# A change to a kernel

A Trainium2 kernel in Tile. Each change is traced through the code before it is run; then its result is given, and at the end why.

## The inputs

The reference program's inputs, by name, type and shape:

~~~text
x: float32 [3125, 256]
src: int32 [53125]
dst: int32 [53125]
edge_weight: float32 [53125]
L0_gnn_W0: float32 [128, 256]
L0_gnn_b0: float32 [128]
L0_gnn_W1: float32 [128, 128]
L0_gnn_b1: float32 [128]
L0_mix_wq: float32 [256, 256]
L0_mix_wk: float32 [256, 256]
L0_mix_wv: float32 [256, 256]
L0_mix_wo: float32 [256, 256]
L0_mix_bo: float32 [256]
L0_mix_ln_k_g: float32 [64]
L0_mix_ln_k_b: float32 [64]
L0_mix_ln_v_g: float32 [64]
L0_mix_ln_v_b: float32 [64]
L0_ffn_gate_w: float32 [256, 8]
L0_ffn_gate_b: float32 [8]
L0_ffn_w1: float32 [8, 256, 1024]
L0_ffn_b1: float32 [8, 1024]
L0_ffn_w2: float32 [8, 1024, 256]
L0_ffn_b2: float32 [8, 256]
~~~

## The kernel

This version passes the check below. Parts that the changes do not touch are left out, as marked.

~~~python
from contextlib import ExitStack
import concourse.bass as bass
import concourse.tile as tile
from concourse import mybir
from concourse.masks import make_identity
from concourse._compat import with_exitstack
FP = mybir.dt.float32
BF = mybir.dt.bfloat16
I32 = mybir.dt.int32
AF = mybir.ActivationFunctionType
ALU = mybir.AluOpType
AX = mybir.AxisListType
PSUM = bass.MemoryType.PSUM
P = 128
N = 3125
D = 256
HD = 128
NE = 53125
NT = 25
NP = NT * P
LAST = N - (NT - 1) * P
SW = 512
STRIPS = [(0, 4), (4, 4), (8, 4), (12, 4), (16, 4), (20, 3), (23, 2)]
EL = 125
EK = NE // EL
# ... lines 26 to 29 left out
NG = N // GR
GC = 125
NC = NG // GC
SLOT = 128
# ... lines 34 to 40 left out
CAP = 489
HALF = 2 * P
BIG = 4
LOW = 208
OUTER = BIG * (HALF // P + -(-(CAP - HALF) // P)) + (NEXP - BIG) * -(-LOW // P)
F = 1024
FC = F // P
XROWS = NEXP * CAP
AHEAD = 15
FILL = 3
EARLY_AT = 3
EARLY = 2
FAR = 1 << 20
# ... lines 54 to 59 stand in the diff
def gps_layer(ctx: ExitStack, tc: tile.TileContext, a: dict, out: bass.AP):
    nc = tc.nc
    adj = nc.dram_tensor("adj", [NP * NP + EW * P, 1], FP, kind="Internal").ap()
    keys = nc.dram_tensor("keys", [NE], FP, kind="Internal").ap()
    xbuf = nc.dram_tensor("xbuf", [XROWS, XW], FP, kind="Internal").ap()
    adj_rows = adj[0 : NP * NP].rearrange("(c r) one -> c (r one)", r=NP)
    const = ctx.enter_context(tc.tile_pool(name="const", bufs=1))
    keep = ctx.enter_context(tc.tile_pool(name="keep", bufs=1))
    small = ctx.enter_context(tc.tile_pool(name="small", bufs=3))
    ps_acc = ctx.enter_context(tc.tile_pool(name="ps_acc", bufs=2, space=PSUM))
    ps_mm = ctx.enter_context(tc.tile_pool(name="ps_mm", bufs=2, space=PSUM))
    def acc(side):
        return ps_acc.tile([P, SW], FP, tag=f"acc{side % 2}", name=f"acc{side % 2}")
    mm_pools = [ps_mm]
    held = {}
    def mm():
        mm_pools.append(mm_pools.pop(0))
        return mm_pools[-1].tile([P, SW], FP, tag="mm", name="mm")
# ... lines 78 to 81 left out
    def load_tiles(queue, dst, src, t0, t1):
# ... lines 83 to 87 left out
        if t1 == NT:
            queue.dma_start(dst[:LAST, NT - 1, :], src[(NT - 1) * P : N, :])
    def inv_sqrt(dst, var, nt):
        v = small.tile([P, 4], FP, tag="nv", name="nv")[:, :nt]
        h = small.tile([P, 4], I32, tag="nh", name="nh")[:, :nt]
        t = small.tile([P, 4], FP, tag="nt", name="nt")[:, :nt]
        nc.vector.tensor_scalar(v, var, EPS, None, op0=ALU.add)
        nc.vector.tensor_scalar(h, v.bitcast(I32), 1, None, op0=ALU.arith_shift_right)
        nc.vector.tensor_scalar(
            dst.bitcast(I32), h, -1.0, float(0x5F3759DF), op0=ALU.mult, op1=ALU.add
        )
        for _ in range(3):
            nc.vector.scalar_tensor_tensor(t, dst, -0.5, dst, op0=ALU.mult, op1=ALU.mult)
            nc.vector.tensor_tensor(t, t, v, ALU.mult)
            nc.vector.scalar_tensor_tensor(dst, t, 1.5, dst, op0=ALU.add, op1=ALU.mult)
    def softmax(dst, src, nt, w):
# ... lines 104 to 110 left out
        nc.vector.tensor_reduce(sm[:, :nt], dst, AX.X, ALU.add)
        nc.vector.reciprocal(sm[:, :nt], sm[:, :nt])
        nc.vector.tensor_tensor(
            dst, dst, sm[:, :nt, None].to_broadcast([P, nt, w]), ALU.mult
        )
    def general():
        with ExitStack() as ph:
            build = ph.enter_context(tc.tile_pool(name="g_build", bufs=1))
            wide = ph.enter_context(tc.tile_pool(name="g_wide", bufs=4))
            junk = ph.enter_context(tc.tile_pool(name="g_junk", bufs=2))
            win = ph.enter_context(tc.tile_pool(name="g_win", bufs=4))
            zero = build.tile([P, NP], FP)
            nc.vector.memset(zero, 0.0)
            def key_of(dst, t_src, t_dst):
                ri = build.tile([EL, EK], I32, tag="ri", name="ri")
                ci = build.tile([EL, EK], I32, tag="ci", name="ci")
# ... lines 127 to 132 left out
                nc.vector.scalar_tensor_tensor(
                    dst, cf, float(NP), rf, op0=ALU.mult, op1=ALU.add
# ... lines 135 to 140 left out
            di = build.tile([EL, EK], I32)
# ... lines 142 to 152 left out
            sums = build.tile([EL, EK], FP)
# ... lines 154 to 159 left out
            def window(w):
# ... lines 161 to 165 left out
                for j in range(EW):
# ... lines 167 to 170 left out
                    nc.vector.scalar_tensor_tensor(
                        jk[:, :n], kb[:EL, :n], key, vb[:EL, :n], op0=ALU.is_equal, op1=ALU.mult,
                        accum_out=sums[:, k : k + 1],
# ... lines 174 to 185 left out
                for k in range(w * EW, (w + 1) * EW):
                    sc = nc.gpsimd.indirect_dma_start(
                        out=adj,
                        out_offset=bass.IndirectOffsetOnAxis(ap=idx[:, k : k + 1], axis=0),
                        in_=sums[:, k : k + 1],
                        in_offset=None,
                        compute_op=ALU.add,
                    )
                    if k > w * EW:
                        tc.declare_no_dep(
                            sc.ins, group=f"window{w}", reason="cells of a window are distinct"
                        )
                    tc.add_to_no_dep_group(f"window{w}", sc.ins)
            for w in range(NWIN):
                window(w)
    CH = 5
    def load_part(pool, s, q, by=CH):
        t0, nt = STRIPS[s]
        c0, w = t0 * P, min(nt * P, N - t0 * P)
        at = pool.tile([P, CH, SW], FP, tag="at", name="at")
        r0, full = q * CH * P, min(CH, (N - q * CH * P) // P)
        for i in range(0, full, by):
            n = min(by, full - i)
            r = r0 + i * P
            nc.sync.dma_start(
                at[:, i : i + n, :w],
                adj_rows[r : r + n * P, c0 : c0 + w].rearrange("(c p) r -> p c r", p=P),
            )
        if full < CH:
            nc.sync.dma_start(at[:LAST, full, :w], adj_rows[r0 + full * P : N, c0 : c0 + w])
        return at
    def multiply(ps, stationary, s, c, a_rows):
        t0, nt = STRIPS[s]
        w = min(nt * P, N - t0 * P)
# ... lines 220 to 225 left out
    def load_constants():
# ... lines 227 to 238 left out
        ones = const.tile([P, P], FP)
        nc.vector.memset(ones, 1.0)
        ln = const.tile([P, 4, 64], FP)
        for i, name in enumerate(("ln_k_g", "ln_v_g", "ln_k_b", "ln_v_b")):
# ... lines 243 to 246 left out
        ri = const.tile([P, P], I32)
        nc.gpsimd.iota(ri, pattern=[[1, P]], base=0, channel_multiplier=-1)
        upto = const.tile([P, P], FP)
        nc.vector.tensor_scalar(upto, ri, 0.0, None, op0=ALU.is_ge)
        pi = const.tile([P, NEXP], I32)
# ... lines 252 to 254 left out
        qi = const.tile([1, NEXP], I32)
        nc.gpsimd.iota(qi, pattern=[[CAP, NEXP]], base=-1, channel_multiplier=0)
        run = const.tile([P, NT + 1, NEXP], FP)
        tok = const.tile([P, NT], I32)
        nc.gpsimd.iota(tok, pattern=[[P, NT]], base=0, channel_multiplier=1)
        s_idx = const.tile([P, NT], I32)
        ki = const.tile([1, NEXP], I32)
        nc.gpsimd.iota(
            ki, pattern=[[-8 * CAP - 1, NEXP]], base=8 + NEXP - 1, channel_multiplier=0
# ... lines 264 to 266 left out
        held.update(
            w0T=w0T, w1T=w1T, b0=b0, b1=b1, gate_b=gate_b, gate_c=gate_c, gate_m=gate_m, g_lo=g_lo, ones=ones, upto=upto,
            rev=rev, qi=qi, run=run, tok=tok, s_idx=s_idx, key_base=key_base, ln=ln,
        )
        def finish():
            pm = mm()
            for d in range(2):
                nc.tensor.matmul(
                    pm[:, :NEXP], ones, gate_w[:, d, :], start=(d == 0), stop=(d == 1)
                )
            yield
            nc.vector.tensor_scalar(gate_m, pm[:, :NEXP], 1.0 / D, None, op0=ALU.mult)
            nc.vector.tensor_tensor(
# ... lines 280 to 285 stand in the diff
    def layer(net, runs):
        xa = keep.tile([P, NT, D], FP, tag="xa", name="xa")
        xn = keep.tile([P, NT, D], FP, tag="xn", name="xn")
        def xn_block(c, d):
            return xn[:, c, d * P : (d + 1) * P]
        def load_x(queue, t0, t1):
            if t1 == NT:
                nc.vector.memset(xa[:, NT - 1, :], 0.0)
            load_tiles(queue, xa, a["x"], t0, t1)
        mid = {}
        def norm_a(s):
# ... lines 297 to 303 left out
            nc.scalar.activation(rs, mv[:, :, 1], AF.Sqrt, bias=eps_t, scale=1.0)
            mid[s] = mv, rs
        def norm_b(s):
# ... lines 307 to 310 left out
            nc.vector.scalar_tensor_tensor(
                nmr, mv[:, :, 0], -1.0, rs, op0=ALU.mult, op1=ALU.mult
            )
            for j in range(nt):
                nc.scalar.activation(
                    xn[:, t0 + j, :], xa[:, t0 + j, :], AF.Identity, bias=nmr[:, j : j + 1],
                    scale=rs[:, j : j + 1],
                )
        def norm_c(s):
            t0, nt = STRIPS[s]
            mid[s] = [mm() for d in range(2)]
            for d, pt in enumerate(mid[s]):
# ... lines 323 to 326 left out
        def norm_d(s):
            t0, nt = STRIPS[s]
            for d, pt in enumerate(mid.pop(s)):
                nc.scalar.copy(xnT[:, d, t0 * P : (t0 + nt) * P], pt[:, : nt * P])
        att_scope = net.enter_context(ExitStack())
        xt_pool = att_scope.enter_context(tc.tile_pool(name="xt_pool", bufs=1, side="right"))
# ... lines 333 to 336 left out
        def from_runs():
            ph = net.enter_context(ExitStack())
            build = ph.enter_context(tc.tile_pool(name="build", bufs=1))
            prep = ph.enter_context(tc.tile_pool(name="prep", bufs=2))
            ps_b = ph.enter_context(tc.tile_pool(name="ps_b", bufs=2, space=PSUM))
            seek = ph.enter_context(tc.tile_pool(name="seek", bufs=1))
            early = ExitStack()
            find = early.enter_context(tc.tile_pool(name="find", bufs=1))
            tab_i = find.tile([EL, EK + 1], I32)
# ... lines 346 to 350 left out
            fi = find.tile([P, 1], I32)
            nc.gpsimd.iota(fi, pattern=[[0, 1]], base=0, channel_multiplier=EK)
            ti = find.tile([P, NG], I32)
            nc.gpsimd.iota(ti, pattern=[[GR, NG]], base=0, channel_multiplier=0)
            gi = find.tile([P, NC], I32)
            nc.gpsimd.iota(gi, pattern=[[GR * GC, NC]], base=0, channel_multiplier=GR)
            si = find.tile([P, P], I32)
# ... lines 358 to 369 left out
            for g in (slice(0, GC), slice(GC, NG)):
                nc.vector.tensor_scalar(
                    part[:, g], thr[:EL, g], tab[:, EK : EK + 1], None, op0=ALU.is_le
                )
                nc.vector.scalar_tensor_tensor(
                    part[:, g], thr[:EL, g], tab[:, 0:1], part[:, g], op0=ALU.is_gt, op1=ALU.mult
                )
            start = build.tile([GC, NC], FP)
            start_i = build.tile([GC, NC], I32)
            lt = seek.tile([GC, EK], FP)
            def search(c):
                one = slice(c, c + 1)
                p = mm()
# ... lines 383 to 385 left out
                nc.vector.scalar_tensor_tensor(
                    lt, p[:GC, :EK], g_thr[:GC, one],
                    held["ones"][:GC, 0:1].to_broadcast([GC, EK]), op0=ALU.is_lt,
                    op1=ALU.mult, accum_out=start[:, one],
                )
                nc.vector.tensor_tensor(start[:, one], start[:, one], p[:GC, EK + 1 :][:, :1], ALU.add)
                nc.vector.tensor_scalar(
                    start_i[:, one], start[:, one], float(NE - SLOT), 0.0, op0=ALU.min, op1=ALU.max
# ... lines 394 to 401 left out
            def gather(c):
                q = prep.tile([GC, 4, SLOT], FP, tag="q", name="q")
                ends = prep.tile([GC, 2, SLOT], I32, tag="ends", name="ends")
                for dst, of in (
                    (ends[:, 0, :], sources), (ends[:, 1, :], targets), (q[:, 3, :], weights)
                ):
                    nc.gpsimd.indirect_dma_start(
                        out=dst,
                        out_offset=None,
                        in_=of,
                        in_offset=bass.IndirectOffsetOnAxis(ap=start_i[:, c : c + 1], axis=0),
                    )
                return q, ends
            turned_c = set()
            def turn_ends(c, q, ends):
                turned_c.add(c)
                cut = prep.tile([GC, 2, SLOT], I32, tag="cut", name="cut")
                nc.vector.tensor_scalar(
                    cut[:, 0, :], ends[:, 0, :], 7, None, op0=ALU.arith_shift_right
                )
                nc.vector.tensor_scalar(
                    cut[:, 1, :], ends[:, 0, :], 127, None, op0=ALU.bitwise_and
                )
                nc.vector.tensor_copy(q[:, 1:3, :], cut)
                nc.vector.tensor_tensor(
                    q[:, 0, :], ends[:, 1, :], g_thr[:GC, c : c + 1].to_broadcast([GC, SLOT]),
                    ALU.subtract,
                )
            def turn_some(c, q, dst, *which):
                pt = mm()
                for i, of in enumerate(which):
                    nc.tensor.transpose(
                        pt[:, i * GC : (i + 1) * GC], q[:, of, :], ident[:GC, :GC]
# ... lines 435 to 439 left out
            def count(c, q):
                hit = prep.tile([GC, SLOT], FP, tag="hit", name="hit")
                nc.vector.tensor_scalar(hit, q[:, 0, :], float(GR) - 0.5, None, op0=ALU.is_lt)
                nc.vector.scalar_tensor_tensor(
                    hit, q[:, 0, :], -0.5, hit, op0=ALU.is_gt, op1=ALU.mult,
                    accum_out=matched[:, c : c + 1],
# ... lines 446 to 448 left out
            for c, piece in enumerate(X_PIECES):
                search(c)
                fetched.append(gather(c))
                load_x(nc.gpsimd, *piece)
            search(2)
            turn_ends(0, *fetched[0])
            turn_some(0, fetched[0][0], edge_h, 1, 2)
            turn_some(0, fetched[0][0], edge, 0, 3)
            sel = ph.enter_context(tc.tile_pool(name="sel", bufs=3))
            spread = ph.enter_context(tc.tile_pool(name="spread", bufs=2))
# ... lines 459 to 465 stand in the diff
            def of_pairs(i, g0, ng, n=CA):
                m = max(1, ng // 2)
                k = ng // m
                two = edge_h[:, i, g0 : g0 + ng].rearrange("p (i j) -> p i j", j=k)
                return two[:, :, None, :].to_broadcast([P, m, n, k])
            def selections(b, nb):
                g0 = b * GB
                ng = min(nb * GB, NG - g0)
# ... lines 474 to 487 left out
                nc.vector.tensor_tensor(in_row, in_row, val.to_broadcast([P, ng, GR]), ALU.mult)
# ... lines 489 to 493 left out
            def prepare(b):
# ... lines 495 to 503 left out
                if b not in some:
                    selections(b, {0: 1, 1: 2}.get(b, 3) if b < last else 1)
                in_row, in_blk = some.pop(b)
                lhs = sel.tile([P, GB, GR, CA], FP, tag="lhs", name="lhs")[:, :ng]
                for j in range(k):
                    nc.vector.tensor_tensor(
                        lhs[:, j::k], in_row[:, j::k, :, None].to_broadcast([P, m, GR, CA]),
                        in_blk[:, :, None, :, j].to_broadcast([P, m, GR, CA]), ALU.mult,
                    )
                made[b] = lhs, cells
            def widen(b):
                lhs, cells = made[b]
                ng = lhs.shape[1]
# ... lines 517 to 525 left out
            def batch(b):
                g0 = b * GB
                ng = min(GB, NG - g0)
                lhs, rhs = made.pop(b)
                st = stage.tile([P, GB, P], FP, tag="st", name="st_rows")
                for j0 in range(0, ng, 4):
                    nj = min(4, ng - j0)
                    p = ps_b.tile([P, SW], FP, tag="b", name="b") if j0 % 8 else acc(1)
# ... lines 534 to 538 left out
                    nc.scalar.copy(
                        st[:GP, j0 : j0 + nj, :],
                        p[:GP, : nj * P].rearrange("p (g b) -> p g b", b=P),
                    )
                    if j0 == 0 and b < last:
                        widen(b + 1)
                rows = adj[g0 * GP * P : (g0 + ng) * GP * P, :].rearrange(
                    "(g p b) one -> p g (b one)", p=GP, b=P
                )
# ... lines 548 to 554 stand in the diff
                return at
            todo = [(0, c) for c in range(NT)]
            more = [(1, c) for c in range(AHEAD)]
            ready, ready_1 = [], []
            sums = {0: ps_0}
            prepare(0)
            widen(0)
            count(0, fetched[0][0])
            fetched.append(gather(2))
            def ask(todo=todo, ready=ready, tag="a0"):
                s, c = todo.pop(0)
                ready.append((s, c, load_rows(s, c, tag), tag))
            def take():
                s, c, rows, tag = ready.pop(0)
                multiply(sums[s], xn_block, s, c, rows)
                return tag
            for b in range(last + 1):
# ... lines 572 to 574 left out
                normed = 0 <= s < len(STRIPS)
                if turned:
                    turn_ends(c, *fetched[c])
                if normed and step == 0:
                    norm_a(s)
                if normed and step == 1:
                    norm_b(s)
                if normed and step == 3:
                    norm_c(s)
                if b in (22, 23):
                    next(finish, None)
                if b == 24:
                    load_w_kv()
                if b < last:
                    prepare(b + 1)
                batch(b)
                if normed and step == 3:
                    norm_d(s)
                if turned:
                    q, _ = fetched[c]
                    turn_some(c, q, edge_h, 1, 2)
                    turn_some(c, q, edge, 0, 3)
                    count(c, q)
                    if c > 1 and c + 2 < NC:
                        fetched.append(gather(c + 2))
                if b in (4, 6):
                    search(1 + b // 2)
                if b == 4:
# ... lines 603 to 609 stand in the diff
            sums[1] = [acc(1) for _ in range(2)]
            todo[:0] = more
            ready += ready_1
            while ready:
                tag = take()
                if todo:
                    ask(tag=tag)
            total = mm()
            nc.tensor.matmul(total[:1, :NC], held["ones"][:GC, 0:1], matched, start=True, stop=True)
            found = build.tile([1, 1], FP)
            nc.vector.tensor_reduce(found, total[:1, :NC], AX.X, ALU.add)
            held["found"] = keep.tile([1, 1], FP, tag="found", name="all_found")
            nc.vector.tensor_scalar(held["found"], found, float(NE), None, op0=ALU.is_equal)
            ph.close()
            return sums
        sums = {}
        if runs:
            with tc.manual_schedule():
                sums = from_runs()
# ... lines 629 to 637 left out
        gnn = net.enter_context(ExitStack())
        zpool = gnn.enter_context(tc.tile_pool(name="zpool", bufs=2))
        parts = gnn.enter_context(ExitStack())
        apool = parts.enter_context(tc.tile_pool(name="apool", bufs=5))
# ... lines 642 to 644 left out
        nc.vector.memset(hT[:, :, N:], 0.0)
        def to_hT(s, ps):
            t0, nt = STRIPS[s]
            c0, w = t0 * P, min(nt * P, N - t0 * P)
            nc.vector.tensor_copy(hT[:, 0, c0 : c0 + w], ps[0][:, :w])
            nc.scalar.copy(hT[:, 1, c0 : c0 + w], ps[1][:, :w])
        if runs:
            to_hT(0, sums[0])
        w0T, w1T, b0, b1, gate_b, gate_c, gate_m, g_lo, ones = (
            held[x]
            for x in ("w0T", "w1T", "b0", "b1", "gate_b", "gate_c", "gate_m", "g_lo", "ones")
        )
        upto, rev, qi, run, tok, s_idx, key_base = (
            held[x] for x in ("upto", "rev", "qi", "run", "tok", "s_idx", "key_base")
        )
        ln = held["ln"]
        nc.vector.memset(run[:, 0, :], 0.0)
        nc.vector.tensor_copy(run[:1, 0, :], qi)
        g_pool = att_scope.enter_context(tc.tile_pool(name="g_pool", bufs=1, side="right"))
        g = g_pool.tile([P, NT, HD], FP)
        att = att_scope.enter_context(tc.tile_pool(name="att", bufs=1, side="right"))
# ... lines 666 to 676 left out
        kvp = kv_scope.enter_context(tc.tile_pool(name="kvp", bufs=2, side="right"))
        def spmm(s, stationary, n, between=lambda i: None, ps=None):
            first = AHEAD // CH if ps else 0
            ps = ps or [acc(s) for _ in range(n)]
            for q in range(first, NT // CH):
                at = load_part(apool, s, q, 1 if first and q == first else CH)
                for i in range(CH):
                    multiply(ps, stationary, s, q * CH + i, at[:, i, :])
# ... lines 685 to 688 left out
        def kv_tile(t):
            pkv = mm()
# ... lines 691 to 774 left out
        for s, (t0, nt) in enumerate(STRIPS):
            if s or not runs:
                ps = spmm(
                    s, xn_block, 2, lambda i: beside(i - NT // CH - AHEAD // CH), sums.get(s)
# ... lines 779 to 782 left out
            if s == FILL:
                empty = hold.tile([P, XW], FP)
                nc.vector.tensor_scalar(
                    empty, hT[:, 0, (FILL + 1) * SW - XW : (FILL + 1) * SW], 0.0, 0.0, op0=ALU.is_lt, op1=ALU.mult
                )
                nc.vector.memset(empty[:, D + 3 :].bitcast(I32), NP)
# ... lines 789 to 794 left out
        late = keep.tile([P, NT, D], FP, tag="xn", name="late")
        s0, h_hi = late[:, :, :HD], late[:, :, HD:]
        kv_scope.close()
        gates = att_scope.enter_context(tc.tile_pool(name="gates", bufs=1, side="right"))
        gate_lo = gates.tile([P, NEXP, HD], FP)
        dots = att_scope.enter_context(tc.tile_pool(name="dots", bufs=1, side="right"))
# ... lines 801 to 808 left out
        def gate_tile(t):
            dot = dots.tile([P, NEXP, HD], FP, tag="dot", name="dot")
            nc.vector.tensor_tensor(
                dot, gate_lo, xa[:, t, None, :HD].to_broadcast([P, NEXP, HD]), ALU.mult
            )
            nc.vector.tensor_reduce(g_lo[:, t, :], dot, AX.X, ALU.add)
        gated = []
        def padded(p, t0, nt, func, **how):
            w = min(nt * P, N - t0 * P)
            zT = zpool.tile([P, SW], FP, tag="zT", name="zT")
# ... lines 819 to 822 left out
        def beside_2(i):
# ... lines 824 to 826 left out
            if gated:
                gate_tile(gated.pop(0))
        spread_gate()
        for s, (t0, nt) in enumerate(STRIPS):
            (p,) = spmm(s, lambda c, d: g[:, c, :], 1, beside_2)
            zT = padded(p, t0, nt, AF.Identity, bias=b0, scale=1.0)
            pz = mm()
# ... lines 834 to 841 left out
            for j in range(0, nt, 2):
                m = min(2, nt - j)
                t = t0 + j
                pt = mm()
# ... lines 846 to 853 left out
                nc.vector.tensor_tensor(
                    lo[:, j : j + m, :], h3[:, :, :HD], s0[:, t : t + m, :], ALU.add
                )
            nc.scalar.activation(lo[:, :nt, :], lo[:, :nt, :], AF.Tanh)
            x = xa[:, t0 : t0 + nt, :HD]
            nc.vector.tensor_tensor(x, x, lo[:, :nt, :], ALU.add)
            gated += range(t0, t0 + nt)
        for t in gated:
            gate_tile(t)
        att_scope.close()
        held_h.close()
        mm_pools.append(net.enter_context(tc.tile_pool(name="ps_m2", bufs=2, space=PSUM)))
# ... lines 866 to 872 stand in the diff
        if not runs:
            masks = net.enter_context(tc.tile_pool(name="masks", bufs=2, side="right"))
        ranked = net.enter_context(tc.tile_pool(name="ranked", bufs=1, side="right"))
        f_w1 = a["f_w1"].rearrange("e (c p) f -> p e c f", p=P)
        f_w2 = a["f_w2"].rearrange("e (c p) d -> p e c d", p=P)
        f_b2 = a["f_b2"].rearrange("(e d) -> e d", d=D)
        f_b1 = a["f_b1"].rearrange("p (e f) -> p e f", f=FC)
        def of_pool(wts):
            return (
                wts.tile([P, 2, F], FP, tag="w1", name="w1"),
                wts.tile([P, FC, D], FP, tag="w2", name="w2"),
                wts.tile([P, FC], FP, tag="b1_e", name="b1_e"),
                wts.tile([P, D], FP, tag="b2_e", name="b2_e"),
            )
        def of_keep(tag):
            flat = keep.tile([P, NT, D], FP, tag=tag, name="w_" + tag).rearrange("p t d -> p (t d)")
            w1, w2, b2, b1 = (
                flat[:, a:b] for a, b in ((0, 2 * F), (2 * F, 4 * F), (4 * F, 4 * F + D),
                                          (4 * F + D, 4 * F + D + FC))
            )
            return (
                w1.rearrange("p (c f) -> p c f", f=F), w2.rearrange("p (c d) -> p c d", d=D), b1, b2
            )
        def expert_weights(space, queue, e):
            one = bass.ds(e, 1)
            w1, w2, b1_e, b2_e = space
            queue.dma_start(w1[:, None], f_w1[:, one])
            queue.dma_start(w2[:, None], f_w2[:, one])
            queue.dma_start(b1_e[:, None], f_b1[:, one])
            queue.dma_start(b2_e[:, None], f_b2[one, :].partition_broadcast(P))
            return w1, w2, b1_e, b2_e
        def early_experts():
            total = mm()
            nc.tensor.matmul(
                total[:, :NEXP], ones, run[:, sum(STRIPS[EARLY_AT]), :], start=True, stop=True
            )
            key = ranked.tile([1, NEXP], FP, name="key")
            nc.vector.scalar_tensor_tensor(
                key, total[:1, :NEXP], 8.0, key_base, op0=ALU.mult, op1=ALU.add
            )
            top = ranked.tile([1, NEXP], FP, name="top_keys")
            nc.vector.max(top, key)
            num = ranked.tile([1, NEXP], I32, name="num")
            nc.vector.tensor_copy(num, top)
            nc.vector.tensor_scalar(num, num, NEXP - 1, None, op0=ALU.bitwise_and)
            nc.vector.tensor_scalar(num, num, -1.0, float(NEXP - 1), op0=ALU.mult, op1=ALU.add)
            row = ranked.tile([1, NEXP], I32, name="first_row")
            nc.vector.tensor_scalar(row, num, float(CAP), None, op0=ALU.mult)
            full = ranked.tile([1, 1], FP, name="full")
            nc.vector.tensor_scalar(
                full, top[:, EARLY - 1 : EARLY], float(8 * HALF), None, op0=ALU.is_ge
            )
            low = ranked.tile([1, NEXP], FP, name="low")
            nc.vector.tensor_scalar(low, key, top[:, BIG - 1 : BIG], None, op0=ALU.is_lt)
            e = nc.gpsimd.value_load(num[0:1, 0:1], min_val=0, max_val=NEXP - 1)
            early = [expert_weights(of_pool(wts_0), nc.gpsimd, e), None]
            gate = ranked.tile([1, NEXP], FP, name="gate_early")
            gate_ins = tc.keep_in_program_order(nc.gpsimd.dma_start(gate, xbuf[0:1, :NEXP]))
            with tc.issue_after(gate_ins.ins):
                for r in range(EARLY):
                    at = nc.gpsimd.value_load(
                        row[0:1, r : r + 1], min_val=0, max_val=(NEXP - 1) * CAP
                    )
                    xe = xe_0.tile([P, 2, XW], FP, tag="xe", name="xe")
                    nc.gpsimd.dma_start(
                        xe, xbuf[bass.ds(at, HALF), :].rearrange("(t p) d -> p t d", p=P)
# ... lines 939 to 948 stand in the diff
            nc.vector.memset(lim[:, 1:2], -1e4)
            nc.vector.memset(lim[:, 2:3], 0.0)
        def turned(xe, slots, xeT, early):
            tiles = [(c, min(P, slots - c)) for c in range(0, slots, P)]
            xs = normed.tile([P, 2, D], FP, tag="xs", name="xs")
            for j, (c, n) in enumerate(tiles):
                norm = nc.vector.tensor_scalar(
                    xs[:n, j, :], xe[:n, j, :D], xe[:n, j, D : D + 1], xe[:n, j, D + 1 : D + 2],
                    op0=ALU.mult, op1=ALU.add,
                )
                if early:
                    tc.keep_in_program_order(norm)
            pt = mm()
            for d in range(2):
                for j, (c, n) in enumerate(tiles):
                    nc.tensor.transpose(
                        pt[:, d * HALF + c : d * HALF + c + n],
                        xs[:n, j, d * P : (d + 1) * P], ident[:n, :n],
# ... lines 967 to 973 stand in the diff
                        p[:, :slots], w1[:, d, f * P : (f + 1) * P], xeT[:, d, :slots],
# ... lines 975 to 986 stand in the diff
                for f in range(FC):
                    nc.tensor.matmul(
                        p[:n, :D], hm[:, f, c : c + n], w2[:, f, :],
                        start=(f == 0), stop=(f == FC - 1),
                    )
                    if f == FC // 2 - 1:
                        if runs:
                            bx = fin.tile([P, D], FP, tag="bx", name="bx")[:n]
                            weighted_bias = nc.vector.scalar_tensor_tensor(
                                bx, b2_e[:n], xe[:n, j, D + 2 : D + 3], xe[:n, j, :D],
                                op0=ALU.mult, op1=ALU.add,
                            )
# ... lines 999 to 1006 stand in the diff
                        accum_out=row_sums[:n, k : k + 1],
                    )
                else:
                    nc.vector.tensor_tensor(y, p[:n, :D], b2_e[:n], ALU.add)
                    nc.scalar.activation(y, y, AF.Copy, scale=xe[:n, j, D + 2 : D + 3])
                    for i in range(3):
                        mk = masks.tile([P, D], I32, tag="mk", name="mk")[:n]
                        if i == 0:
                            nc.vector.tensor_scalar(mk, y, FMAX, None, op0=ALU.is_gt)
                        elif i == 1:
                            nc.vector.tensor_scalar(mk, y, -FMAX, None, op0=ALU.is_lt)
                        else:
# ... lines 1019 to 1035 stand in the diff
            for _ in outer(*half):
                pass
        front = []
        def chain(group, halves):
            for (w1, w2, b1_e, b2_e), xe, slots, space in halves:
                xeT, hm = space()
                turned(xe, slots, xeT, group == "early")
                yield
# ... lines 1044 to 1050 stand in the diff
                xeT_0.tile([P, 2, HALF], FP, tag="xeT", name="xeT"),
                hm_0.tile([P, FC, HALF], FP, tag="hm", name="hm"),
            )
        routing = net.enter_context(ExitStack())
        strip = routing.enter_context(tc.tile_pool(name="strip", bufs=2, side="right"))
        rpool = routing.enter_context(tc.tile_pool(name="rpool", bufs=3, side="right"))
        def tail(s, p):
            t0, nt = STRIPS[s]
            tiles = slice(t0, t0 + nt)
# ... lines 1060 to 1069 left out
            pz = mm()
# ... lines 1071 to 1077 left out
            nc.vector.tensor_tensor(
                s1, pz[:, : nt * HD].rearrange("p (t d) -> p t d", d=HD),
                b1[:, None, :].to_broadcast([P, nt, HD]), ALU.add,
# ... lines 1081 to 1084 left out
            for j in range(nt):
                nc.scalar.activation(
                    s1[:, j, :], s1[:, j, :], AF.Exp, bias=mx[:, j : j + 1], scale=1.0,
                    accum_out=sm[:, j : j + 1],
# ... lines 1089 to 1092 left out
            nc.gpsimd.tensor_copy(rows[:, :, D + 3].bitcast(I32), tok[:, tiles])
            nc.vector.reciprocal(sm, sm)
            for j in range(nt):
                nc.vector.scalar_tensor_tensor(
                    s1[:, j, :], s1[:, j, :], sm[:, j : j + 1], h_hi[:, t0 + j, :],
                    op0=ALU.mult, op1=ALU.add,
                )
            nc.scalar.activation(s1, s1, AF.Tanh)
            nc.vector.tensor_tensor(x[:, :, HD:], xa[:, tiles, HD:], s1, ALU.add)
            xT = strip.tile([P, SW], FP, tag="xT", name="xT")
            pt = mm()
# ... lines 1104 to 1107 left out
            pg = mm()
# ... lines 1109 to 1121 left out
            nc.vector.tensor_tensor(
                logit, pg[:, : nt * NEXP].rearrange("p (t e) -> p t e", e=NEXP), g_lo[:, tiles, :],
                ALU.add,
            )
            nc.vector.tensor_tensor(logit, logit, wide_(rs), ALU.mult)
            nc.vector.tensor_tensor(
                logit, logit, gate_b[:, None, :].to_broadcast([P, nt, NEXP]), ALU.add
# ... lines 1129 to 1132 left out
            nc.vector.tensor_tensor(oh, logit, wide_(top), ALU.is_ge)
            nc.vector.tensor_tensor(oh, oh, rev[:, None, :].to_broadcast([P, nt, NEXP]), ALU.mult)
# ... lines 1135 to 1151 left out
            end = st1("end")
# ... lines 1153 to 1166 left out
            for j in range(nt):
                t = t0 + j
                n = P if t < NT - 1 else LAST
                sc = nc.gpsimd.indirect_dma_start(
                    out=xbuf,
                    out_offset=bass.IndirectOffsetOnAxis(ap=s_idx[:n, t : t + 1], axis=0),
                    in_=rows[:n, j, :],
                    in_offset=None,
                    bounds_check=XROWS - 1,
                    oob_is_err=False,
# ... lines 1177 to 1188 left out
        with tc.manual_schedule(engines={mybir.EngineType.PE}):
            behind = iter(())
            end = len(STRIPS) - 1
            for s in range(len(STRIPS)):
                at = (0, 2, 3, 4) if s < end else (0, 4)
# ... lines 1194 to 1203 left out
            last = tail(end, p)
            parts.close()
            wts = net.enter_context(tc.tile_pool(name="wts", bufs=2))
            def weights(r, space=None):
# ... lines 1208 to 1210 left out
                e = nc.sync.value_load(num[0:1, r : r + 1], min_val=0, max_val=NEXP - 1)
                return expert_weights(space, nc.sync, e)
            if runs:
# ... lines 1214 to 1216 left out
                for of in (
                    ahead, last, behind, ahead, last, behind, ahead, behind, ahead, last, ahead,
                    last, last,
                ):
                    next(of, None)
                for _ in ahead:
                    pass
                outer_end(*front.pop())
            else:
                fetched = {}
                for of in (behind, last):
                    for _ in of:
                        pass
            routing.close()
            ffn = net.enter_context(tc.tile_pool(name="ffn", bufs=2))
            xe_pool = net.enter_context(tc.tile_pool(name="xe_pool", bufs=4))
            def space():
                return (
                    ffn.tile([P, 2, HALF], FP, tag="xeT", name="xeT"),
                    ffn.tile([P, FC, HALF], FP, tag="hm", name="hm"),
                )
            def tokens(at, slots):
                xe = xe_pool.tile([P, 2, XW], FP, tag="xe", name="xe")
                n = slots // P
                nc.sync.dma_start(
                    xe[:, :n, :], xbuf[bass.ds(at, n * P), :].rearrange("(t p) d -> p t d", p=P)
                )
                if n * P < slots:
                    nc.sync.dma_start(
                        xe[: slots - n * P, n, :], xbuf[bass.ds(at + n * P, slots - n * P), :]
                    )
                return xe
            gate = ranked.tile([1, NEXP], FP, name="gate_late")
            gate_ins = tc.keep_in_program_order(nc.sync.dma_start(gate, xbuf[0:1, :NEXP]))
            if runs:
                total = mm()
                nc.tensor.matmul(total[:, :NEXP], ones, run[:, NT, :], start=True, stop=True)
                many = ranked.tile([1, NEXP], FP, name="many")
                nc.vector.scalar_tensor_tensor(
                    many, total[:1, :NEXP], 8.0, key_base, op0=ALU.mult, op1=ALU.add
                )
                nc.vector.tensor_scalar(many, many, float(8 * LOW + 8), None, op0=ALU.is_ge)
                nc.vector.tensor_tensor(many, many, low, ALU.mult)
                right = ranked.tile([1, 1], FP, name="right")
                nc.vector.tensor_reduce(right, many, AX.X, ALU.max)
                nc.vector.tensor_scalar(right, right, 0.5, None, op0=ALU.is_lt)
                nc.vector.tensor_tensor(right, right, full, ALU.mult)
                nc.vector.tensor_tensor(right, right, held["found"], ALU.mult)
            upper = HALF, CAP - HALF
            if runs:
                others = [(r, 0, HALF) for r in range(EARLY, BIG)]
                others = [x for r, *first in others for x in ((r, *first), (r, *upper))]
                others += [(r, *upper) for r in range(EARLY)]
                todo = []
                for r in range(BIG, NEXP):
                    todo.append((r, 0, LOW))
                    todo.append(others.pop(0))
                    if len(others) > NEXP - r - 1:
                        todo.append(others.pop(0))
                have = {r: early[r][0] for r in range(EARLY)} | fetched
            else:
                todo = [x for e in range(NEXP) for x in ((e, 0, HALF), (e, *upper))]
                have = {}
            rows_of = {}
            def slots_of(i):
                if i < len(todo) and i not in rows_of:
                    r, skip, n = todo[i]
                    at = r * CAP
                    if runs:
                        at = nc.sync.value_load(
                            row[0:1, r : r + 1], min_val=0, max_val=(NEXP - 1) * CAP
                        )
                    rows_of[i] = tokens(at + skip, n)
            def work():
                for i, (r, skip, n) in enumerate(todo):
                    for k in range(3):
                        slots_of(i + k)
                    if i == 0 and runs:
                        have[BIG + 1] = weights(BIG + 1, of_keep("xn"))
                        have[EARLY + 1] = weights(EARLY + 1, of_keep("xa"))
# ... lines 1297 to 1326 stand in the diff
    from concourse.bass_utils import run_bass_kernel_spmd
    v = {k: np.asarray(x) for k, x in inputs.items()}
    by_column = lambda x: x.reshape(EK, EL).T
    laid = {
        "x": v["x"],
        "src": v["src"].reshape(EL, EK),
        "dst": v["dst"].reshape(EL, EK),
        "src_c": by_column(v["src"]),
        "dst_c": by_column(v["dst"]),
# ... lines 1336 to 1341 left out
        "wkv": np.concatenate([v["L0_mix_wk"].T, v["L0_mix_wv"].T], axis=1),
# ... lines 1343 to 1351 left out
        "f_b1": v["L0_ffn_b1"].reshape(NEXP, FC, P).transpose(2, 0, 1).reshape(P, NEXP * FC),
# ... lines 1353 to 1357 left out
    for name, x in laid.items():
        x = np.ascontiguousarray(x)
        arrays[f"in_{name}"] = x
        args[name] = nc.dram_tensor(
            f"in_{name}", x.shape, mybir.dt.from_np(x.dtype), kind="ExternalInput"
        ).ap()
    out = nc.dram_tensor("out_0", (N, D), FP, kind="ExternalOutput").ap()
# ... lines 1365 to 1368 left out
~~~

## The check

Each version is built for the chip and then run in the instruction-level simulator with its race detector on. The run must end, and the outputs must be finite and agree with the reference within bounds. A version can fail by a data race, a semaphore race, a deadlock, NaN or inf, wrong values, a read of memory that it has not written, or a refusal by the build. The simulator fills memory that was never written with NaN and refuses most reads of bytes that still belong to an earlier tile. Tile gives a tile its slot at its first write; tiles of one tag take their slots in the order in which the code first writes them, while other ready work may be reordered; a deadlock over slots is found when the kernel is built.

## Change 1, to the kernel above

~~~diff
--- before.py
+++ after.py
@@ -54,6 +54,7 @@
 XW = D + 4
 EPS = 1e-5
 FMAX = 3.4028234663852886e38
+BOUND = 1e15
 def rows_all(ap, offset, n):
     return bass.AP(tensor=ap.tensor, offset=ap.offset + offset, ap=[[0, P], [1, n]])
 @with_exitstack
@@ -280,6 +281,8 @@
                 gate_c, gate_w, gate_m[:, None, :].to_broadcast([P, 2, NEXP]), ALU.subtract
             )
         return finish()
+    y_end = keep.tile([P, 2, D], FP, tag="y_end", name="y_end")
+    to_end = keep.tile([P, 2], I32, tag="to_end", name="to_end")
     def network(runs):
         with ExitStack() as net:
             layer(net, runs)
@@ -459,7 +462,7 @@
             pre = ph.enter_context(tc.tile_pool(name="pre", bufs=2))
             wide = ph.enter_context(tc.tile_pool(name="wide", bufs=2))
             stage = ph.enter_context(tc.tile_pool(name="stage", bufs=3))
-            first_a = ph.enter_context(tc.tile_pool(name="first_a", bufs=4))
+            first_a = ph.enter_context(tc.tile_pool(name="first_a", bufs=1))
             ps_0 = [acc(0) for _ in range(2)]
             some, made = {}, {}
             last = NG // GB
@@ -548,7 +551,7 @@
                 nc.sync.dma_start(rows[:112], st[:112, :ng, :])
                 nc.sync.dma_start(rows[112:GP], st[112:GP, :ng, :])
             def load_rows(s, c, tag):
-                at = first_a.tile([P, SW], FP, tag=tag, name=tag)
+                at = first_a.tile([P, SW], FP, tag=tag, name=tag, bufs=4 if tag == "a0" else 3)
                 k = P if c < NT - 1 else LAST
                 c0 = STRIPS[s][0] * P
                 nc.sync.dma_start(at[:k], adj_rows[c * P : c * P + k, c0 : c0 + SW])
@@ -603,7 +606,7 @@
                     fetched.append(gather(3))
                 while (todo[0][1] + 1) * P <= (b - 1) * GB * GR:
                     ask()
-                if last - 6 < b <= last - 2:
+                if last - 5 < b <= last - 2:
                     ask(more, ready_1, "a1")
                 while len(ready) > 2 and b > NORM_AT + 1:
                     take()
@@ -866,7 +869,7 @@
         net.callback(mm_pools.remove, mm_pools[-1])
         wts_0 = net.enter_context(tc.tile_pool(name="wts_0", bufs=EARLY, side="right"))
         xe_0 = net.enter_context(tc.tile_pool(name="xe_0", bufs=EARLY, side="right"))
-        fin = net.enter_context(tc.tile_pool(name="fin", bufs=4, side="right"))
+        fin = net.enter_context(tc.tile_pool(name="fin", bufs=3, side="right"))
         hm_0 = net.enter_context(tc.tile_pool(name="hm_0", bufs=EARLY, side="right"))
         xeT_0 = net.enter_context(tc.tile_pool(name="xeT_0", bufs=1, side="right"))
         normed = net.enter_context(tc.tile_pool(name="normed", bufs=2, side="right"))
@@ -939,10 +942,12 @@
                     )
                     early[r] = [early[r], xe, HALF, space_0]
             return early, num, row, full, low
+        final = {}
         if runs:
             tiles_done = iter(range(OUTER))
             row_sums = ranked.tile([P, OUTER], FP, name="row_sums")
             nc.vector.memset(row_sums, 0.0)
+            bounds = ranked.tile([P, FC + FC // 2 + 1], FP, name="bounds")
         else:
             lim = ranked.tile([P, 3], FP, name="lim")
             nc.vector.memset(lim[:, 0:1], 1e4)
@@ -967,7 +972,10 @@
                     )
             nc.scalar.copy(xeT[:, :, :slots], pt.rearrange("p (d s) -> p d s", d=2)[:, :, :slots])
         def inner(xeT, hm, w1, b1_e, slots):
+            sums = {}
             for f in range(FC):
+                if final:
+                    sums = {"accum_out": bounds[:, f : f + 1]}
                 p = acc(f)
                 for d in range(2):
                     nc.tensor.matmul(
@@ -975,12 +983,31 @@
                         start=(d == 0), stop=(d == 1),
                     )
                 nc.scalar.activation(
-                    hm[:, f, :slots], p[:, :slots], AF.Relu, bias=b1_e[:, f : f + 1], scale=1.0
+                    hm[:, f, :slots], p[:, :slots], AF.Relu, bias=b1_e[:, f : f + 1], scale=1.0,
+                    **sums,
+                )
+        def squares(w2, b2_e):
+            for i in range(FC // 2 + 1):
+                of = w2[:, 2 * i : 2 * i + 2, :] if i < FC // 2 else b2_e
+                junk = normed.tile([P, 2, D], FP, tag="xs", name="squares")
+                nc.scalar.activation(
+                    junk if i < FC // 2 else junk[:, 0, :], of, AF.Square,
+                    accum_out=bounds[:, FC + i : FC + i + 1],
                 )
         def apart(group, ins):
             tc.declare_no_dep(ins.ins, group=group, reason="tokens have rows of their own")
             tc.add_to_no_dep_group(group, ins.ins)
+        def to_rows(y, tokens):
+            return nc.gpsimd.indirect_dma_start(
+                out=out,
+                out_offset=bass.IndirectOffsetOnAxis(ap=tokens, axis=0),
+                in_=y,
+                in_offset=None,
+                bounds_check=N - 1,
+                oob_is_err=False,
+            )
         def outer(hm, xe, w2, b2_e, slots, group):
+            ends = final and group == "final"
             for j, c in enumerate(range(0, slots, P)):
                 n = min(P, slots - c)
                 p = mm()
@@ -999,8 +1026,14 @@
                             if group == "early":
                                 tc.keep_in_program_order(weighted_bias)
                         yield
-                y = fin.tile([P, D], FP, tag="y", name="y")[:n]
-                if runs:
+                if ends and c + P >= slots:
+                    final["load"]()
+                y = y_end[:n, j, :] if ends else fin.tile([P, D], FP, tag="y", name="y")[:n]
+                if ends:
+                    nc.vector.scalar_tensor_tensor(
+                        y, p[:n, :D], xe[:n, j, D + 2 : D + 3], bx, op0=ALU.mult, op1=ALU.add
+                    )
+                elif runs:
                     k = next(tiles_done)
                     nc.vector.scalar_tensor_tensor(
                         y, p[:n, :D], xe[:n, j, D + 2 : D + 3], bx, op0=ALU.mult, op1=ALU.add,
@@ -1019,17 +1052,8 @@
                             nc.vector.tensor_tensor(mk, y, y, ALU.not_equal)
                         nc.vector.copy_predicated(y, mk, lim[:n, i : i + 1].to_broadcast([n, D]))
                     nc.vector.tensor_tensor(y, y, xe[:n, j, :D], ALU.add)
-                sc = nc.gpsimd.indirect_dma_start(
-                    out=out,
-                    out_offset=bass.IndirectOffsetOnAxis(
-                        ap=xe[:n, j, D + 3 : D + 4].bitcast(I32), axis=0
-                    ),
-                    in_=y,
-                    in_offset=None,
-                    bounds_check=N - 1,
-                    oob_is_err=False,
-                )
-                apart(group, sc)
+                if not ends:
+                    apart(group, to_rows(y, xe[:n, j, D + 3 : D + 4].bitcast(I32)))
                 if c + P < slots:
                     yield
         def outer_end(*half):
@@ -1044,7 +1068,7 @@
                 if front:
                     yield from outer(*front.pop())
                 inner(xeT, hm, w1, b1_e, slots)
-                front.append((hm, xe, w2, b2_e, slots, group))
+                front.append((hm, xe, w2, b2_e, slots, "final" if final else group))
                 yield
         def space_0():
             return (
@@ -1297,30 +1321,78 @@
                     for q, skip_q, _ in todo[i : i + 2 if runs else i + 1]:
                         if q not in have:
                             have[q] = weights(q)
+                    if i == len(todo) - 1 and runs:
+                        squares(have[r][1], have[r][3])
+                        final.update(load=load_right, xe=rows_of[i])
                     yield have[r], rows_of.pop(i), n, space
+            def load_right():
+                _, (final["right"],) = nc.values_load_multi_w_load_instructions(
+                    right_i, min_val=0, max_val=1,
+                    skip_runtime_bounds_check_because="a comparison makes it 0 or 1",
+                )
             with tc.issue_after(gate_ins.ins):
                 for _ in chain("out", work()):
                     pass
-                outer_end(*front.pop())
-            if runs:
-                finite = ranked.tile([P, OUTER], FP, name="finite")
-                n_finite = ranked.tile([P, 1], FP, name="n_finite")
-                nc.vector.tensor_scalar(finite, row_sums, -FMAX, None, op0=ALU.is_ge)
-                nc.vector.scalar_tensor_tensor(
-                    finite, row_sums, FMAX, finite, op0=ALU.is_le, op1=ALU.mult,
-                    accum_out=n_finite,
-                )
-                total = mm()
-                nc.tensor.matmul(total[:1, :1], ones[:, 0:1], n_finite, start=True, stop=True)
-                held["right"] = keep.tile([1, 1], I32, tag="right", name="right_i")
-                nc.vector.scalar_tensor_tensor(
-                    held["right"], total[:1, :1], P * OUTER - 0.5, right, op0=ALU.is_ge,
-                    op1=ALU.mult,
-                )
+                ending = outer(*front.pop())
+                final_tiles = P, CAP - HALF - P
+                if runs:
+                    next(ending)
+                    n_sums = OUTER - 2
+                    finite = ranked.tile([P, OUTER], FP, name="finite")
+                    n_finite = ranked.tile([P, 2], FP, name="n_finite")
+                    nc.vector.tensor_scalar(
+                        finite[:, :n_sums], row_sums[:, :n_sums], -FMAX, None, op0=ALU.is_ge
+                    )
+                    nc.vector.scalar_tensor_tensor(
+                        finite[:, :n_sums], row_sums[:, :n_sums], FMAX, finite[:, :n_sums],
+                        op0=ALU.is_le, op1=ALU.mult, accum_out=n_finite[:, 0:1],
+                    )
+                    n_bounds = bounds.shape[1]
+                    nc.vector.scalar_tensor_tensor(
+                        finite[:, :n_bounds], bounds, BOUND, ones[:, :n_bounds], op0=ALU.is_le,
+                        op1=ALU.mult, accum_out=n_finite[:, 1:2],
+                    )
+                    total = mm()
+                    for i in range(2):
+                        nc.tensor.matmul(
+                            total[:1, :1], ones[:, 0:1], n_finite[:, i : i + 1], start=(i == 0),
+                            stop=(i == 1),
+                        )
+                    nc.vector.scalar_tensor_tensor(
+                        right, total[:1, :1], P * (n_sums + n_bounds) - 0.5, right, op0=ALU.is_ge,
+                        op1=ALU.mult,
+                    )
+                    right_i = keep.tile([1, 1], I32, tag="right", name="right_i")
+                    nc.vector.tensor_copy(right_i, right)
+                with tc.manual_schedule(engines={mybir.EngineType.Pool, mybir.EngineType.DVE}):
+                    if runs:
+                        next(ending)
+                        each = mm()
+                        nc.tensor.matmul(each[:, :1], ones[0:1, :], right, start=True, stop=True)
+                        far = ranked.tile([P, 1], FP, name="far")
+                        nc.vector.tensor_scalar(
+                            far, each[:, :1], 0.5, float(FAR), op0=ALU.is_lt, op1=ALU.mult
+                        )
+                        for j, n in enumerate(final_tiles):
+                            nc.vector.tensor_scalar(
+                                to_end[:n, j : j + 1], final["xe"][:n, j, D + 3 : D + 4].bitcast(I32),
+                                far[:n], None, op0=ALU.add,
+                            )
+                    for _ in ending:
+                        pass
+                if runs:
+                    held["right"] = final["right"]
+                    held["ends"] = [
+                        lambda j=j, n=n: apart(
+                            "end", to_rows(y_end[:n, j, :], to_end[:n, j : j + 1])
+                        )
+                        for j, n in enumerate(final_tiles)
+                    ]
     network(True)
-    right_v = nc.values_load(held["right"][0:1, 0:1], min_val=0, max_val=1)
-    with tc.If(right_v < 1, preferred_fallthrough_block=False):
+    with tc.If(held["right"] < 1, preferred_fallthrough_block=False):
         network(False)
+    for scatter in held["ends"]:
+        scatter()
 def kernel(**inputs):
     import numpy as np
     import concourse.bacc as bacc
~~~

### Trace

1. Hunks in order.
   - `BOUND = 1e15` is a new constant.
   - `y_end` ([128,2,256] fp32) and `to_end` ([128,2] int32) are added to `keep`.
   - `first_a` goes to `bufs=1`, with per-tag counts of 4 for "a0" and 3 for "a1". The a1 asks run for `last - 5 < b <= last - 2`.
   - `fin` goes from 4 to 3 buffers.
   - `final` and `bounds` ([128,13]) are added.
   - `inner` gains an accumulator output. `squares` uses tag "xs" of `normed`.
   - `to_rows` is factored out, and `outer` gains an `ends` path.
   - `front` can carry the group "final".
   - `work` calls `squares` and fills `final`.
   - The finiteness test moves inside the last `outer` and uses `mm()` banks.
   - The register load moves into `load_right`. The two last scatters run after the `If`.

2. `first_a`. Are there more a1 tiles than slots? The asks fall at b = last-4, last-3 and last-2, which is three tiles for three slots. After the loop, `ask(tag=tag)` follows `take()`, so every new tile of a tag comes after a `multiply` that frees one of that tag. The remaining 12 entries of `more` are put at the front of `todo`. No slot cycle arises. The `bufs=` argument of `tile` is assumed to be accepted by the builder.

3. Does the last item have two tiles? `others` starts with 6 entries: (2,0,256), (2,256,233), (3,0,256), (3,256,233), (0,256,233), (1,256,233). With NEXP taken as 8 (the keys use a factor of 8 and the mask `NEXP - 1`):
   - r=4 pops two, because 5 > 3.
   - r=5 pops two, because 3 > 2.
   - r=6 pops one.
   - r=7 pops one, which is (1,256,233).

   So the last item has tiles of 128 and 105, and `final_tiles = P, CAP - HALF - P` is 128 and 489-256-128=105. These agree.

4. Count of `row_sums`. OUTER = 4·(2+2)+4·2 = 24. The early halves use 4 columns. The chain has 6·2+4·2 = 20, of which the last item takes none. So 22 columns are used, and `n_sums = OUTER - 2` is 22. `row_sums` also has its memset.

5. When does `final` turn on? `work` updates it just before yielding the last item. `chain` then calls `turned`, and next `yield from outer(*front.pop())` for the previous item. That tuple carries "out", so `final and group == "final"` is False there and its two sums are still taken. Then `inner` of the last item sees `final` and writes `bounds[:, 0..7]`. The early chain runs while `final` is empty.

6. Is all of `bounds` written before it is read? `inner` writes 8 columns over all 128 partitions. `squares` with FC//2=4 writes columns 8 to 11 from `w2[:, 2i:2i+2, :]`, and column 12 from `b2_e`. That makes 13 = FC+FC//2+1. `have[1]` comes from `early[1][0]`; the lines that fill its weights are left out, but `expert_weights` returns w2 at index 1 and b2 at index 3. The Trainium skill says ACTIVATE takes SBUF or PSUM operands with an accumulator output whatever the table. The `junk` tile is never read, so its unwritten half in the last call does no harm.

7. "xs" has two slots. The five junk tiles and then the last `xs` reuse slots read by earlier transposes on PE, which precede in program order. ACT writing junk waits on PE work that needs nothing later. No cycle forms.

8. `outer` as `ending`. Each tile yields at f == 3, and tile 0 yields again at its end.
   - The first `next` stops mid tile 0, after its `bx`.
   - Then come the counting and `right_i`.
   - The second `next` finishes tile 0 and its `y_end[:128,0,:]`.
   - Then `each`, `far` and `to_end` are made.
   - The loop runs tile 1, calling `final["load"]()` at c=128, since 128+128 >= 233.

   Is `right_i` bound by then? It is assigned between the first and second `next`, and the closure reads it later, so it is.

9. Does `total` break the open accumulation of tile 0? `total` is another `mm()` tile with its own bank, because PSUM tiles are padded to one bank. The Trainium skill confines the clear by `first_mm` to the bank of the output. `mm()` alternates pools of two buffers: p0, total, each, p1 give two in each pool, and older tiles have readers earlier in program order. PE waits for `n_finite`, which needs only earlier sums and `bounds`; neither needs the second half of tile 0. DVE's `bx` of tile 0 is earlier too. No circle results.

10. Arithmetic of `right`. `n_finite[:, 0]` counts 22 and `[:, 1]` counts 13. The sum over partitions is 128·35 = 4480, tested against 4479.5, so the flag stays 1 for a sound run. `finite[:, :13]` is overwritten by a second DVE instruction, a write order that Tile tracks. Each `scalar_tensor_tensor` has at most one PSUM input (`total` or `p`), which is legal.

11. Operands of `to_end`. The input is an int32 view of column D+3, the pointer scalar is fp32 `far[:n]`, and the output is int32. Sums stay near 1048576+3200, below 2^24, so they are exact. `each` is ones[0:1,:] against `right` with K=1, legal, and fills all 128 partitions. `final["xe"]` is taken before `rows_of.pop(i)` and its bytes are tracked by this read.

12. Who writes the delayed scatters' data? `y_end[:128,0]`, `y_end[:105,1]`, `to_end[:128,0]` and `to_end[:105,1]` are all written before the `If`, on DVE, and read with the same row counts. `keep` is still open outside `net`. If `right` is 0, indices exceed N-1 and `oob_is_err=False` drops them, so the second network's rows stay. If it is 1, tokens land, and NP=3200 is dropped as before. The new group "end" exempts only the pair from each other; the order against earlier "out" writes stays tracked.

13. The removed block. The old `values_load` followed the whole network; now the value is read on each engine behind `right_i`, a write Tile tracks. `held["right"]` is then a register value, and `network(False)` neither replaces it nor `held["ends"]`. The load is traced inside nested schedules; program order there puts it after every producer, so no engine waits on a later one.

14. `fin` with 3. "y" and "bx" each have three slots. The fourth early `bx` needs y1's read, earlier on DVE; the fourth `y` needs y1's scatter, which depends on no later write. In `network(False)` the final path is off, and `ending` is simply drained.

15. Space. `keep` grows by 2056 bytes of data. `first_a` falls from 8 to 7 tiles of 2048, and `fin` by 2·1024 with `bx`. Totals in the middle phases cannot be formed.

16. Weighing. No access without a writer or an order was found. The riskiest new access is the pair of scatters after the `If`, closed by `to_end[:n, j : j + 1]` and `y_end[:n, j, :]` being written with those same extents. What remains open is space in phases not printed and the builder's acceptance of the early register load. The forecast is a pass.

Verdict before the run: it passes the check (chance of passing: 77 in 100).

### Result

The version passed the check. It also gave the right result on a Trainium2 chip.

## Why change 1 passed

A near version read memory that it had not written, or went out of bounds:

~~~text
RuntimeError: Attempt to read data for sbuf tensor xe_5794 (id: 856) accessed memory that's potentially conflicting with
  - xe_5162 (line 1263, id: 797)
~~~

From that version to this one:

~~~diff
--- before.py
+++ after.py
@@ -1335,4 +1335,5 @@
                     pass
                 ending = outer(*front.pop())
+                final_tiles = P, CAP - HALF - P
                 if runs:
                     next(ending)
@@ -1373,7 +1374,9 @@
                             far, each[:, :1], 0.5, float(FAR), op0=ALU.is_lt, op1=ALU.mult
                         )
-                        nc.vector.tensor_scalar(
-                            to_end, final["xe"][:, :, D + 3].bitcast(I32), far, None, op0=ALU.add
-                        )
+                        for j, n in enumerate(final_tiles):
+                            nc.vector.tensor_scalar(
+                                to_end[:n, j : j + 1], final["xe"][:n, j, D + 3 : D + 4].bitcast(I32),
+                                far[:n], None, op0=ALU.add,
+                            )
                     for _ in ending:
                         pass
@@ -1381,6 +1384,8 @@
                     held["right"] = final["right"]
                     held["ends"] = [
-                        lambda j=j, n=n: to_rows(y_end[:n, j, :], to_end[:n, j : j + 1])
-                        for j, n in enumerate((P, CAP - HALF - P))
+                        lambda j=j, n=n: apart(
+                            "end", to_rows(y_end[:n, j, :], to_end[:n, j : j + 1])
+                        )
+                        for j, n in enumerate(final_tiles)
                     ]
     network(True)
~~~

The place most easily broken was the last item's token read. `todo` ends with (1, 256, 233), and `tokens` writes its second tile only as `xe[: slots - n * P, n, :]`: 233 - 128 = 105 rows. Rows 105 to 127 of that column keep whatever an earlier `xe` left in the slot.

The rule comes from the check: the simulator refuses most reads of bytes that still belong to an earlier tile. The passing loop over `final_tiles = P, CAP - HALF - P` (128 and 105) reads `final["xe"][:n, j, D + 3 : D + 4]`, exactly what was written, and writes `to_end[:n, j : j + 1]`. The scatter then reads those rows and `y_end[:n, j, :]`.

The near version read `final["xe"][:, :, D + 3]` in one instruction, all 128 rows of both tiles. The message reports a read of `xe_5794` that potentially conflicts with `xe_5162`, both of the tag "xe". The stale owner is likely the full 256-slot tile (2, 0, 256): with four slots taken in turn it lies eight tiles back, and the tile between, (3, 256, 233), wrote only 105 rows there. The message does not name the item.

Those extra indices fed no scatter, since its slice already stopped at 105 rows; the near version's effect on a chip is not run.

The trace in hindsight. The forecast was right. Steps 3 and 12 carry it: step 3 derives 128 and 105, step 12 matches the row counts of `to_end` and `y_end` between writer and scatter. The gap is step 11, which checks dtype and says the bytes "are tracked by this read" but never compares the rows read from `xe` with the 105 that `tokens` wrote, the risk the near version hit.

The recounts hold: 22 sums, 13 bounds, 4480 against 4479.5, 12 remaining entries, 2056 bytes.

Step 2 assumed that `tile` accepts `bufs=`; step 3 assumed NEXP is 8; step 6 rested on left-out weight lines; step 15 could form no total. The pass settles the builder's acceptance of `bufs=` and the register load, and the space.

To carry over. When a change adds a read of a tile whose last part is filled only partly from a reused slot, compare the rows and columns read with those the load wrote, even where the extra results are never used.
